# A change to a kernel

A Trainium2 kernel in Tile for eight cores. Each change is traced through the code before it is run; then its result is given, and at the end why.

## The inputs

From the reference program:

~~~python
kernel_name = 'mk_sandwich_d1_jaxref_r8_2a0493'
~~~

The reference program's inputs, by name, type and shape, before any split over the cores:

~~~text
L0_attn_x: bfloat16 [4, 512, 256]
L0_attn_Wq: bfloat16 [2048, 256]
L0_attn_Wkv: bfloat16 [256, 256]
L0_attn_Wkvh: bfloat16 [32, 256]
L0_attn_Wg: bfloat16 [32, 256]
L0_attn_Wout: bfloat16 [256, 2048]
L0_ffn_router: bfloat16 [256, 8]
L0_ffn_w_up_gate: bfloat16 [8, 256, 352]
L0_ffn_w_down: bfloat16 [8, 176, 256]
L0_ffn_shared_w_up_gate: bfloat16 [256, 1408]
L0_ffn_shared_w_down: bfloat16 [704, 256]
~~~

## The kernel

This version passes the check below.

~~~python
import numpy as np
import ml_dtypes
import concourse.bass as bass
import concourse.tile as tile
from concourse import mybir
BF = mybir.dt.bfloat16
F32 = mybir.dt.float32
AF = mybir.ActivationFunctionType
OP = mybir.AluOpType
AX = mybir.AxisListType
CAP = 640.0
ISQ = float(1.0 / np.sqrt(128.0))
def input_shard_spec():
    return {"L0_attn_x": (("core_a", "core_b"), None, None),
            "L0_attn_Wout": (None, ("core_a", "core_b", "hbm"))}
def _consts():
    inv = 10000.0 ** (-np.arange(0, 128, 2, dtype=np.float64) / 128)
    ang = np.arange(512)[None, :] * inv[:, None]
    cos = np.concatenate([np.cos(ang), np.cos(ang)], 0)
    sin = np.concatenate([-np.sin(ang), np.sin(ang)], 0)
    sel = np.zeros((128, 128))
    for e in range(8):
        sel[e, 16 * e:16 * e + 16] = 1.0
    tab = np.concatenate([cos, sin, sel], 1)
    coef = np.zeros((8, 128, 16))
    for p in range(8):
        for r in range(8):
            coef[p, :, r] = 1.0 if (r // 2) < (p // 2) else 0.0
            coef[p, :, 8 + r] = 1.0 if r == (p ^ 1) else 0.0
    f = lambda v: np.ascontiguousarray(v.astype(ml_dtypes.bfloat16))
    return f(tab), f(coef)
def kernel(tc: tile.TileContext, ins: dict, outs: list) -> None:
    nc = tc.nc
    tab, coef_np = _consts()
    tab_d = nc.inline_tensor(tab, name="rope_tab")
    coef_d = nc.inline_tensor(coef_np, name="coef_tab")
    x = ins["L0_attn_x"]
    out = outs[0]
    with tc.sbuf_pool(name="sb", bufs=1) as sb, tc.sbuf_pool(name="rot", bufs=3) as rot, \
            tc.psum_pool(name="ps", bufs=1) as ps, tc.manual_schedule():
        def T(shape, dt, name):
            return sb.tile(shape, dt, name=name)
        TAGBUFS = {"sa": 2, "sb": 1, "q": 1, "o": 3, "acc": 1}
        def bank(shape, dt, name, tag):
            return ps.tile(shape, dt, name=name, tag=tag, bufs=TAGBUFS[tag])
        def R(shape, dt, name):
            return rot.tile(shape, dt, name=name, tag=name)
        xk = T([128, 4, 256], BF, "xk")
        xr = x[0].rearrange("(j p) e -> p j e", p=128)
        nc.sync.dma_start(out=xk[:, 0:2, :], in_=xr[:, 0:2, :])
        nc.scalar.dma_start(out=xk[:, 2:4, :], in_=xr[:, 2:4, :])
        nc.scalar.preload_act_table_set("natural_log_exp_and_others")
        whg = T([64, 256], BF, "whg")
        wkv = T([128, 2, 256], BF, "wkv")
        nc.sync.dma_start(out=whg[0:32, :], in_=ins["L0_attn_Wg"][:, :])
        nc.scalar.dma_start(out=whg[32:64, :], in_=ins["L0_attn_Wkvh"][:, :])
        nc.sync.dma_start(out=wkv[:], in_=ins["L0_attn_Wkv"][:, :].rearrange("(b p) e -> p b e", p=128))
        cst = T([128, 1152], BF, "cst")
        wo = T([128, 2, 256], BF, "wo")
        wq = T([128, 16, 256], BF, "wq")
        for s in range(4):
            nc.sync.dma_start(out=wq[:, 4 * s:4 * s + 4, :],
                              in_=ins["L0_attn_Wq"][512 * s:512 * (s + 1), :].rearrange("(h p) e -> p h e", p=128))
            if s == 0:
                nc.sync.dma_start(out=cst[:], in_=tab_d[:, :])
                nc.sync.dma_start(out=wo[:], in_=ins["L0_attn_Wout"][:, :].rearrange("(b p) d -> p b d", p=128))
        cosk = cst[:, 0:512]
        sink = cst[:, 512:1024]
        sel = cst[0:8, 1024:1152]
        ones32 = T([128, 128], F32, "ones32")
        nc.vector.memset(ones32[:], 1.0)
        ones = T([128, 128], BF, "ones")
        nc.vector.memset(ones[:], 1.0)
        eps = T([128, 1], F32, "eps")
        nc.vector.memset(eps[:], 1e-5)
        ident = T([128, 128], BF, "ident")
        nc.gpsimd.affine_select(ident[:], ones[:], [[1, 128]], OP.is_equal, 0.0, base=0, channel_multiplier=-1)
        tri32 = T([128, 2, 128], F32, "tri32")
        nc.gpsimd.affine_select(tri32[:, 0, :], ones32[:], [[1, 128]], OP.is_gt, 0.0, base=0, channel_multiplier=-1)
        nc.gpsimd.affine_select(tri32[:, 1, :], ones32[:], [[1, 128]], OP.is_ge, 0.0, base=0, channel_multiplier=-1)
        cent = T([128, 2, 256], BF, "cent")
        nc.gpsimd.memset(cent[:], -1.0 / 256)
        for b in range(2):
            nc.gpsimd.tensor_scalar(cent[:, b, 128 * b:128 * (b + 1)], ident[:], 1.0, -1.0 / 256, OP.mult, OP.add)
        pid = nc.gpsimd.partition_id()
        c = pid % 2
        psel = T([128, 64], BF, "psel")
        nc.gpsimd.tensor_copy(psel[:].unsqueeze(2), ident[:].rearrange("p (i two) -> p i two", two=2)[:, :, bass.ds(c, 1)])
        mask = T([128, 64], BF, "mask")
        nc.gpsimd.tensor_copy(
            mask[:].unsqueeze(2), tri32[:, 1, :].rearrange("p (i two) -> p i two", two=2)[:, :, bass.ds(c, 1)])
        cq = T([128, 2, 256], BF, "cq")
        nc.gpsimd.tensor_copy(
            cq[:].unsqueeze(3), cst[:, 0:1024].rearrange("p (a i two) -> p a i two", a=2, two=2)[:, :, :, bass.ds(c, 1)])
        cosq, sinq = cq[:, 0, :], cq[:, 1, :]
        xq = T([128, 2, 256], BF, "xq")
        nc.gpsimd.dma_start(
            out=xq[:],
            in_=x[0].rearrange("(nb p two) e -> two p nb e", p=128, two=2)[bass.ds(c, 1)].rearrange("o p nb e -> p (o nb) e"))
        coef = T([128, 16], BF, "coef")
        nc.gpsimd.dma_start(out=coef[:], in_=coef_d[bass.ds(pid, 1), :, :].rearrange("o p f -> p (o f)"))
        vp = T([128, 4, 128], BF, "vp")
        vs = [T([128, 4, 130], BF, "vs%d" % h) for h in range(16)]
        for v in vs:
            nc.gpsimd.memset(v[:, :, 128:129], 1.0)
        wdum = T([128, 512], BF, "wdum")
        nc.vector.memset(wdum[:], 0.0)
        pt = []
        for i in range(4):
            p = T([128, 1280], BF, "pt%d" % i)
            nc.vector.memset(p[:, 256:320], 0.0)
            nc.vector.memset(p[:, 896:960], 0.0)
            pt.append(p)
        warm0 = bank([128, 512], F32, "warm", "acc")
        def dummy(n, tag=None):
            warm = warm0 if tag is None else bank([128, 512], F32, "warm", tag)
            for i in range(n):
                nc.tensor.matmul(warm[:], lhsT=wdum[:, 0:128], rhs=wdum[:], start=True, stop=True)
        wqT = [T([128, 2, 4, 128], BF, "wqT%d" % g) for g in range(4)]
        qrot = [T([128, 2, 256], BF, "qrot%d" % pr) for pr in range(8)]
        oTs = {}
        rl = T([128, 16, 2], F32, "rl")
        woT = T([128, 8, 512], BF, "woT")
        qstage = {}
        def wq_tr(g, tag):
            w_ps = bank([128, 2, 4, 128], BF, "wq_ps", tag)
            for hh in range(4):
                for k in range(2):
                    nc.tensor.transpose(w_ps[:, k, hh, :], wq[:, 4 * g + hh, 128 * k:128 * (k + 1)], ident[:])
            return w_ps
        def wq_ev(g, w_ps, eng):
            eng(wqT[g][:], w_ps[:])
        def q_proj(pr, tag="q"):
            q_ps = bank([128, 2, 256], F32, "q_ps", tag)
            for hh in range(2):
                for k in range(2):
                    nc.tensor.matmul(q_ps[:, hh, :], lhsT=wqT[pr // 2][:, k, 2 * (pr % 2) + hh, :], rhs=xqT[:, k, :],
                                     start=(k == 0), stop=(k == 1))
            q_sb = R([128, 2, 256], BF, "q_sb")
            nc.scalar.copy(q_sb[:], q_ps[:])
            q_sw = R([128, 2, 256], BF, "q_sw")
            nc.sync.dma_start(out=q_sw[0:64, :, :], in_=q_sb[64:128, :, :])
            nc.sync.dma_start(out=q_sw[64:128, :, :], in_=q_sb[0:64, :, :])
            qstage[pr] = (q_sb, q_sw)
        def q_rope(pr, add=nc.vector):
            bc = lambda t: t.unsqueeze(1).to_broadcast([128, 2, 256])
            q_sb, q_sw = qstage.pop(pr)
            qc = R([128, 2, 256], BF, "qc")
            nc.vector.tensor_tensor(qc[:], q_sb[:], bc(cosq), OP.mult)
            qs = R([128, 2, 256], BF, "qs")
            nc.vector.tensor_tensor(qs[:], q_sw[:], bc(sinq), OP.mult)
            add.tensor_tensor(qrot[pr][:], qc[:], qs[:], OP.add)
        def rstd(mv, n, name):
            rs = R([128, n], F32, "rs" + name)
            lnv = R([128, n], F32, "lnv" + name)
            nc.scalar.activation(lnv[:].unsqueeze(2), mv[:, :, 1:2], AF.Ln, bias=eps[:])
            nc.scalar.activation(rs[:], lnv[:], AF.Exp, scale=-0.5)
            return rs
        xl = T([128, 4, 256], BF, "xl")
        xkT = T([128, 2, 512], BF, "xkT")
        mvs, rss = [], []
        for half in range(2):
            st = R([128, 2, 6], F32, "stx")
            mv = R([128, 2, 2], F32, "mvx")
            for i in range(2):
                nc.vector.bn_stats(st[:, i, :], xk[:, 2 * half + i, :])
            for i in range(2):
                nc.vector.bn_aggr(mv[:, i, :], st[:, i, :])
            mvs.append(mv)
            rss.append(rstd(mv, 2, "x"))
        for j in range(4):
            nc.vector.tensor_scalar(xl[:, j, :], xk[:, j, :], mvs[j // 2][:, j % 2, 0:1], rss[j // 2][:, j % 2:j % 2 + 1],
                                    OP.subtract, OP.mult)
        dummy(7)
        wkvT_ps = bank([128, 2, 320], BF, "wkvT_ps", "sa")
        for k in range(2):
            nc.tensor.transpose(wkvT_ps[:, k, 256:320], whg[:, 128 * k:128 * (k + 1)], ident[0:64, 0:64])
            for b in range(2):
                nc.tensor.transpose(wkvT_ps[:, k, 128 * b:128 * (b + 1)], wkv[:, b, 128 * k:128 * (k + 1)], ident[:])
        wkvT = T([128, 2, 320], BF, "wkvT")
        nc.scalar.copy(wkvT[:], wkvT_ps[:])
        xT_ps = [bank([128, 2, 256], BF, "xT_ps%d" % i, "o" if i else "q") for i in range(2)]
        xq_ps = bank([128, 2, 256], F32, "xq_ps", "q")
        for j in range(4):
            for k in range(2):
                nc.tensor.transpose(xT_ps[j // 2][:, k, 128 * (j % 2):128 * (j % 2 + 1)], xl[:, j, 128 * k:128 * (k + 1)], ident[:])
            if j == 1:
                nc.scalar.copy(xkT[:, :, 0:256], xT_ps[0][:])
        nc.vector.tensor_copy(xkT[:, :, 256:512], xT_ps[1][:])
        for j in range(4):
            for k in range(2):
                nc.tensor.matmul(xq_ps[:, k, 64 * j:64 * j + 64], lhsT=xl[:, j, 128 * k:128 * (k + 1)], rhs=psel[:], start=True, stop=True)
        xqT = T([128, 2, 256], BF, "xqT")
        nc.scalar.copy(xqT[:], xq_ps[:])
        w0 = wq_tr(0, "sa")
        wq_ev(0, w0, nc.vector.tensor_copy)
        hd_ps = bank([128, 4, 64], F32, "hd_ps", "o")
        for j in range(4):
            for k in range(2):
                nc.tensor.matmul(hd_ps[:, j, :], lhsT=xkT[:, k, 128 * j:128 * (j + 1)], rhs=wkvT[:, k, 256:320],
                                 start=(k == 0), stop=(k == 1))
        ab = T([128, 4, 32], F32, "ab")
        nc.scalar.activation(ab[:], hd_ps[:, :, 0:32], AF.Abs)
        nc.scalar.activation(ab[:], ab[:], AF.Exp, scale=-1.0)
        nc.scalar.activation(ab[:], ab[:], AF.Ln, bias=ones32[:, 0:1])
        woTs = T([128, 512], BF, "woTs")
        woT_ps = bank([128, 2, 256], F32, "woT_ps", "o")
        for hh in range(2):
            for b in range(2):
                nc.tensor.matmul(woT_ps[:, hh, :], lhsT=wo[:, b, 128 * hh:128 * (hh + 1)], rhs=cent[:, b, :],
                                 start=(b == 0), stop=(b == 1))
        nc.vector.tensor_copy(woTs[:], woT_ps[:].rearrange("p a b -> p (a b)"))
        with tc.collective(replica_groups=[list(range(8))], shared_outs=[woT[:]], sems=1) as cc:
            (recv,) = cc.sems
            inc = cc.remote_dma_broadcast_einops(woT[:], woTs[:], remote_sem=recv, repeat="R p f -> S p R f")
            cc.wait_inc(recv, inc, acquire=[woT[:]])
        lf = T([128, 4, 32], F32, "lf")
        nc.vector.scalar_tensor_tensor(lf[:], hd_ps[:, :, 0:32], 0.0, ab[:], OP.min, OP.subtract)
        def prefix(dst, src, tri):
            nc.tensor.matmul(dst[:], lhsT=tri, rhs=src[:], start=True, stop=False, skip_group_check=True)
            for j in range(3):
                nc.tensor.matmul(dst[:, j + 1:4, :], lhsT=ones32[:], rhs=src[:, j:j + 1, :].to_broadcast([128, 3 - j, 32]),
                                 start=False, stop=(j == 2), skip_group_check=True)
        kp_ps = bank([128, 512], F32, "kp_ps", "sa")
        for k in range(2):
            nc.tensor.matmul(kp_ps[:], lhsT=wkvT[:, k, 0:128], rhs=xkT[:, k, :], start=(k == 0), stop=(k == 1))
        kc = T([128, 512], BF, "kc")
        ks = T([128, 512], BF, "ks")
        kr = T([128, 512], BF, "kr")
        nc.vector.tensor_tensor(kc[:], kp_ps[:], cosk, OP.mult)
        q0_ps = bank([128, 2, 256], F32, "q0_ps", "q")
        q0s_ps = bank([128, 2, 256], F32, "q0s_ps", "o")
        for hh in range(2):
            for k in range(2):
                nc.tensor.matmul(q0_ps[:, hh, :], lhsT=wqT[0][:, k, hh, :], rhs=xqT[:, k, :], start=(k == 0), stop=(k == 1))
        L_ps = bank([128, 4, 32], F32, "L_ps", "o")
        prefix(L_ps, lf, tri32[:, 0, :])
        ks_ps = bank([128, 512], F32, "ks_ps", "sa")
        for hf in range(2):
            for k in range(2):
                nc.tensor.matmul(ks_ps[64 * hf:64 * hf + 64, :], lhsT=wkvT[:, k, 64 - 64 * hf:128 - 64 * hf], rhs=xkT[:, k, :],
                                 start=(k == 0), stop=(k == 1))
        ce = T([128, 4, 32], F32, "ce")
        nc.scalar.activation(ce[:], L_ps[:], AF.Exp)
        q_proj(1, tag="acc")
        qc0 = R([128, 2, 256], BF, "qc")
        nc.vector.tensor_tensor(qc0[:], q0_ps[:], cosq.unsqueeze(1).to_broadcast([128, 2, 256]), OP.mult)
        av = T([128, 4, 32], F32, "av")
        nc.vector.tensor_tensor(av[:], ce[:], hd_ps[:, :, 32:64], OP.mult)
        kh_ps = bank([128, 4, 32], F32, "kh_ps", "o")
        for hh in range(2):
            for hf in range(2):
                for k in range(2):
                    nc.tensor.matmul(q0s_ps[64 * hf:64 * hf + 64, hh, :], lhsT=wqT[0][:, k, hh, 64 - 64 * hf:128 - 64 * hf],
                                     rhs=xqT[:, k, :], start=(k == 0), stop=(k == 1))
        prefix(kh_ps, av, tri32[:, 1, :])
        nc.vector.tensor_tensor(ks[:], ks_ps[:], sink, OP.mult)
        nc.vector.tensor_tensor(kr[:], kc[:], ks[:], OP.add)
        qs0 = R([128, 2, 256], BF, "qs")
        nc.vector.tensor_tensor(qs0[:], q0s_ps[:], sinq.unsqueeze(1).to_broadcast([128, 2, 256]), OP.mult)
        nc.gpsimd.tensor_tensor(qrot[0][:, 1, :], qc0[:, 1, :], qs0[:, 1, :], OP.add)
        nc.vector.tensor_tensor(qrot[0][:, 0, :], qc0[:, 0, :], qs0[:, 0, :], OP.add)
        khk = T([128, 4, 16], F32, "khk")
        nc.scalar.mul(khk[:], kh_ps[:, :, 0:16], ISQ)
        khv = T([128, 4, 16], F32, "khv")
        nc.vector.tensor_copy(khv[:], kh_ps[:, :, 16:32])
        def v_scale(h):
            for g in range(2):
                nc.gpsimd.tensor_tensor(vs[h][:, 2 * g:2 * g + 2, 0:128], vp[:, 2 * g:2 * g + 2, :],
                                        khv[:, 2 * g:2 * g + 2, h:h + 1].to_broadcast([128, 2, 128]), OP.mult)
        def scores(h):
            p = pt[h % 4]
            sa = bank([128, 448], F32, "sa", "sa")
            s2 = s2all[:, 256 * (h % 2):256 * (h % 2) + 192]
            dst = [sa[:, 0:256], sa[:, 256:448], s2[:, 0:128], s2[:, 128:192]]
            for j in range(4):
                nc.tensor.matmul(dst[j], lhsT=kr[:, 128 * j:128 * (j + 1)], rhs=qrot[h // 2][:, h % 2, 64 * j:256], start=True, stop=True)
            for j in range(4):
                nc.scalar.activation(p[:, 256 * j + 64 * j:256 * (j + 1)], dst[j], AF.Exp, scale=khk[:, j, h:h + 1])
        def mask_diag(h):
            diag = pt[h % 4][:].rearrange("p (j s) -> p j s", s=320)[:, :, 0:64]
            nc.vector.tensor_tensor(diag, diag, mask[:].unsqueeze(1).to_broadcast([128, 4, 64]), OP.mult)
        s2all = bank([128, 512], F32, "s2all", "sb")
        obank, osbs = {}, {}
        def pv(h, tag="o"):
            p = pt[h % 4]
            ob = bank([128, 512], F32, "o_ps", tag)
            o_ps = ob[:, 0:260].rearrange("p (a b) -> p a b", a=2)
            obank[h] = (o_ps, ob[:, 384:512].bitcast(BF).rearrange("p (a b) -> p a b", a=2))
            for nb in range(2):
                jm = 2 * nb + 2
                for j in range(jm):
                    nc.tensor.matmul(o_ps[:, nb, 0:129], lhsT=p[:, 256 * j + 128 * nb:256 * j + 128 * (nb + 1)],
                                     rhs=vs[h][:, j, 0:129], start=(j == 0), stop=(j == jm - 1))
        def pv_recip(h):
            nc.vector.reciprocal(rl[:, h, :].unsqueeze(2), obank[h][0][:, :, 128:129])
        def pv_norm(h):
            o_sb = R([128, 2, 128], BF, "o_sb")
            nc.vector.tensor_tensor(o_sb[:], obank[h][0][:, :, 0:128], rl[:, h, :].unsqueeze(2).to_broadcast([128, 2, 128]), OP.mult)
            osbs[h] = o_sb
        def o_tr(h):
            ot_ps = obank[h][1]
            o_sb = osbs.pop(h)
            for nb in range(2):
                nc.tensor.transpose(ot_ps[:, nb, :], o_sb[:, nb, :], ident[:])
            oT = R([128, 256], BF, "oT")
            nc.vector.tensor_copy(oT[:].rearrange("p (a b) -> p a b", a=2), ot_ps)
            oTs[h] = oT
        def w_out(h):
            oT = oTs.pop(h)
            for nb in range(2):
                nc.tensor.matmul(acc[:, nb, :], lhsT=oT[:, 128 * nb:128 * (nb + 1)],
                                 rhs=woT[:, h // 2, 256 * (h % 2):256 * (h % 2) + 256],
                                 start=(h == 0 and nb == 0), stop=(h == 15), skip_group_check=True)
        wrt = T([128, 2, 8], BF, "wrt")
        wsg = T([128, 2, 1472], BF, "wsg")
        nc.vector.memset(wsg[:, :, 1408:1472], 0.0)
        wgu = T([128, 2, 2, 8, 176], BF, "wgu")
        wgs = wgu[:].rearrange("p a k e (r c) -> p a k c (e r)", c=11)
        wsd = T([128, 6, 256], BF, "wsd")
        nc.vector.memset(wsd[64:128, 5, :], 0.0)
        wdn = T([128, 11, 256], BF, "wdn")
        wsg_r = ins["L0_ffn_shared_w_up_gate"][:, :].rearrange("(k p) m -> p k m", p=128)
        loads = [(wrt[:], ins["L0_ffn_router"][:, :].rearrange("(k p) e -> p k e", p=128)),
                 (wsg[:, 0, 0:1408], wsg_r[:, 0, :]), (wsg[:, 1, 0:1408], wsg_r[:, 1, :])]
        for k in range(2):
            for a in range(2):
                loads.append((wgu[:, a, k, :, :],
                              ins["L0_ffn_w_up_gate"][:, 128 * k:128 * (k + 1), 176 * a:176 * (a + 1)].rearrange("e p m -> p e m")))
        loads.append((wsd[:, 0:5, :], ins["L0_ffn_shared_w_down"][0:640, :].rearrange("(j p) d -> p j d", p=128)))
        loads.append((wsd[0:64, 5, :], ins["L0_ffn_shared_w_down"][640:704, :]))
        loads.append((wdn[:], ins["L0_ffn_w_down"][:, :, :].rearrange("e (r c) d -> (e r) c d", c=11)))
        trip = T([128, 128], BF, "trip")
        tri = T([128, 128], BF, "tri")
        ident32 = T([128, 128], F32, "ident32")
        wr32 = T([128, 2, 8], F32, "wr32")
        xmv = T([128, 2, 2], F32, "xmv")
        xs, vx = xmv[:, :, 0:1], xmv[:, :, 1:2]
        xqc = T([128, 2, 256], F32, "xqc")
        for it in range(16):
            inr = lambda h: 0 <= h < 16
            scores(it)
            if it == 0:
                vp_ps = bank([128, 4, 128], F32, "vp_ps", "acc")
                for j in range(4):
                    for k in range(2):
                        nc.tensor.matmul(vp_ps[:, j, :], lhsT=xkT[:, k, 128 * j:128 * (j + 1)], rhs=wkvT[:, k, 128:256],
                                         start=(k == 0), stop=(k == 1))
                nc.vector.tensor_copy(vp[:], vp_ps[:])
                v_scale(0)
            for h in range(1, 4) if it == 0 else range(it + 3, min(it + 4, 16)):
                v_scale(h)
            if it == 0:
                acc = bank([128, 2, 256], F32, "acc_o", "acc")
            if it in (0, 1, 2):
                wtr = wq_tr(it + 1, "o" if it else "q")
                wq_ev(it + 1, wtr, nc.vector.tensor_copy)
            prs = {1: (2, 3), 2: (4,), 3: (5,), 5: (6,), 7: (7,)}.get(it, ())
            rp = {0: 1, 2: 2, 4: 3, 5: 4, 7: 5, 9: 6, 11: 7}.get(it)
            rope = rp is not None
            if rope and rp == 1:
                q_rope(rp)
            if inr(it - 1):
                mask_diag(it - 1)
            if inr(it - 2):
                pv(it - 2)
                pv_recip(it - 2)
            if inr(it - 3):
                o_tr(it - 3)
            if inr(it - 2):
                pv_norm(it - 2)
            if rope and rp > 1:
                q_rope(rp, nc.gpsimd if rp in (4,) else nc.vector)
            for pr in prs:
                q_proj(pr, "o" if pr == 3 else "q")
            if it in (12, 13):
                xst = R([128, 6], F32, "xst")
                nc.vector.bn_stats(xst[:], xq[:, it - 12, :])
                nc.vector.bn_aggr(xmv[:, it - 12, :], xst[:])
            if inr(it - 4):
                w_out(it - 4)
            if loads:
                d_, s_ = loads.pop(0)
                nc.sync.dma_start(out=d_, in_=s_)
        nc.gpsimd.tensor_copy(ident32[:], ident[:])
        nc.gpsimd.tensor_copy(wr32[:], wrt[:])
        nc.gpsimd.tensor_copy(trip[:].unsqueeze(1), tri32[:, bass.ds(c, 1), :])
        nc.gpsimd.tensor_copy(tri[:], tri32[:, 0, :])
        nc.gpsimd.tensor_tensor(xqc[:], xq[:], xs.to_broadcast([128, 2, 256]), OP.subtract)
        pv(14, "q")
        mask_diag(15)
        pv_recip(14)
        o_tr(13)
        pv_norm(14)
        w_out(12)
        pv(15, "sa")
        w_out(13)
        rlf = rl[:].rearrange("p a b -> p (a b)")
        okb = T([128, 2, 32], BF, "okb")
        fl_ps = bank([128, 32], F32, "fl_ps", "sa")
        pv_recip(15)
        nc.vector.tensor_scalar(okb[:, 0, :], rlf, 1e30, None, OP.is_lt)
        nc.vector.tensor_scalar(okb[:, 1, :], rlf, 1e-30, None, OP.is_gt)
        pv_norm(15)
        o_tr(14)
        for nb in range(2):
            nc.tensor.matmul(fl_ps[0:1, :], lhsT=ones[:, 0:1], rhs=okb[:, nb, :], start=(nb == 0), stop=(nb == 1))
        fl32 = T([1, 32], F32, "fl32")
        fl = T([1, 1], F32, "fl")
        nc.scalar.activation(fl32[:], fl_ps[0:1, :], AF.Copy, accum_out=fl[:])
        o_tr(15)
        w_out(14)
        w_out(15)
        flag = nc.values_load(fl[0:1, 0:1].bitcast(mybir.dt.int32))
        with tc.If(flag != 0x46000000):
            bias = T([128, 4, 256], F32, "bias")
            nc.vector.memset(bias[:], -1e30)
            for j in range(4):
                nc.vector.tensor_scalar(bias[:, j, 64 * j:64 * j + 64], mask[:], 1e30, -1e30, OP.mult, OP.add)
                if j < 3:
                    nc.vector.memset(bias[:, j, 64 * j + 64:256], 0.0)
            nc.tensor.matmul(acc[:].rearrange("p a b -> p (a b)"), lhsT=wdum[:, 0:128], rhs=wdum[:], start=True, stop=False,
                             skip_group_check=True)
            qh = T([128, 256], BF, "qh")
            vh = T([128, 4, 130], BF, "vh")
            kh = T([128, 4], F32, "kh")
            wh = T([128, 256], BF, "wh")
            t = T([128, 4, 256], F32, "t")
            tm = T([128, 2, 256], F32, "tm")
            mm = T([128, 2], F32, "mm")
            dm = T([128, 2, 128], F32, "dm")
            pe = T([128, 4, 256], BF, "pe")
            rr = T([128, 2], F32, "rr")
            oo = T([128, 2, 128], BF, "oo")
            ot = T([128, 2, 128], BF, "ot")
            nc.gpsimd.memset(vh[:, :, 128:129], 1.0)
            qall = T([128, 16, 256], BF, "qall")
            for pr in range(8):
                nc.gpsimd.tensor_copy(qall[:, 2 * pr:2 * pr + 2, :], qrot[pr][:])
            with tc.For_i(0, 16) as h:
                nc.gpsimd.tensor_copy(qh[:].unsqueeze(1), qall[:, bass.ds(h, 1), :])
                nc.gpsimd.tensor_tensor(vh[:, :, 0:128], vp[:], khv[:, :, bass.ds(h, 1)].to_broadcast([128, 4, 128]), OP.mult)
                nc.gpsimd.tensor_copy(kh[:].unsqueeze(2), khk[:, :, bass.ds(h, 1)])
                nc.gpsimd.tensor_copy(wh[:].unsqueeze(1),
                                      woT[:].rearrange("p r (two e) -> p (r two) e", two=2)[:, bass.ds(h, 1), :])
                for jj in range(2):
                    s_ps = bank([128, 2, 256], F32, "s_ps", "sa")
                    for j in range(2):
                        nc.tensor.matmul(s_ps[:, j, :], lhsT=kr[:, 256 * jj + 128 * j:256 * jj + 128 * j + 128], rhs=qh[:], start=True, stop=True)
                        nc.vector.scalar_tensor_tensor(t[:, 2 * jj + j, :], s_ps[:, j, :], kh[:, 2 * jj + j:2 * jj + j + 1],
                                                       bias[:, 2 * jj + j, :], OP.mult, OP.add)
                nc.vector.tensor_tensor(tm[:], t[:, 0:2, :], t[:, 2:4, :], OP.max)
                nc.vector.tensor_tensor(tm[:, 0, :], tm[:, 0, :], tm[:, 1, :], OP.max)
                mt_ps = bank([128, 2, 128], F32, "mt_ps", "q")
                for nb in range(2):
                    nc.tensor.transpose(mt_ps[:, nb, :], tm[:, 0, 128 * nb:128 * nb + 128], ident32[:])
                nc.vector.tensor_reduce(mm[:].unsqueeze(2), mt_ps[:], AX.X, OP.max)
                nc.vector.tensor_tensor(dm[:], ident32[:].unsqueeze(1).to_broadcast([128, 2, 128]),
                                        mm[:].unsqueeze(2).to_broadcast([128, 2, 128]), OP.mult)
                mb_ps = bank([128, 256], F32, "mb_ps", "q")
                nc.tensor.matmul(mb_ps[:], lhsT=ones32[:], rhs=dm[:].rearrange("p a b -> p (a b)"), start=True, stop=True)
                nc.vector.tensor_tensor(t[:], t[:], mb_ps[:].unsqueeze(1).to_broadcast([128, 4, 256]), OP.subtract)
                nc.scalar.activation(pe[:], t[:], AF.Exp)
                of_ps = bank([128, 2, 130], F32, "of_ps", "o")
                for nb in range(2):
                    for j in range(4):
                        nc.tensor.matmul(of_ps[:, nb, 0:129], lhsT=pe[:, j, 128 * nb:128 * nb + 128], rhs=vh[:, j, 0:129],
                                         start=(j == 0), stop=(j == 3))
                nc.vector.reciprocal(rr[:].unsqueeze(2), of_ps[:, :, 128:129])
                nc.vector.tensor_tensor(oo[:], of_ps[:, :, 0:128], rr[:].unsqueeze(2).to_broadcast([128, 2, 128]), OP.mult)
                ott_ps = bank([128, 2, 128], BF, "ott_ps", "q")
                for nb in range(2):
                    nc.tensor.transpose(ott_ps[:, nb, :], oo[:, nb, :], ident[:])
                nc.vector.tensor_copy(ot[:], ott_ps[:])
                for nb in range(2):
                    nc.tensor.matmul(acc[:, nb, :], lhsT=ot[:, nb, :], rhs=wh[:], start=False, stop=False, skip_group_check=True)
        y = T([128, 2, 256], F32, "y")
        def stats(src, name):
            st = R([128, 6], F32, "st" + name)
            mv = R([128, 1, 2], F32, "mv" + name)
            nc.vector.bn_stats(st[:], src)
            nc.vector.bn_aggr(mv[:, 0, :], st[:])
            return mv, rstd(mv, 1, name)
        yc = [T([128, 256], F32, "yc%d" % nb) for nb in range(2)]
        x2T_ps = [bank([128, 2, 128], F32, "x2T_ps%d" % nb, "sa") for nb in range(2)]
        x2T = [T([128, 2, 128], BF, "x2T%d" % nb) for nb in range(2)]
        x2T32 = [T([128, 2, 128], F32, "x2T32%d" % nb) for nb in range(2)]
        dummy(10, "q")
        sta, mva, ra, cov, u, vy, ry = [[None] * 2 for _ in range(7)]
        def a_stats(nb):
            sta[nb] = R([128, 6], F32, "sta")
            nc.vector.bn_stats(sta[nb][:], acc[:, nb, :])
        def a_aggr(nb):
            mva[nb] = R([128, 1, 2], F32, "mva")
            nc.vector.bn_aggr(mva[nb][:, 0, :], sta[nb][:])
            ra[nb] = rstd(mva[nb], 1, "a")
        def a_cov(nb):
            cov[nb] = R([128, 1], F32, "cov")
            junk = R([128, 256], BF, "junk")
            nc.vector.scalar_tensor_tensor(junk[:], acc[:, nb, :], 2.0 / 256, xqc[:, nb, :], OP.mult, OP.mult, accum_out=cov[nb][:])
        def y_u(nb):
            u[nb] = R([128, 1], F32, "u")
            nc.vector.scalar_tensor_tensor(u[nb][:], mva[nb][:, 0, 1:2], ra[nb][:], cov[nb][:], OP.mult, OP.add)
        def y_var(nb):
            vy[nb] = R([128, 1, 2], F32, "vy")
            nc.vector.scalar_tensor_tensor(vy[nb][:, 0, 1:2], u[nb][:], ra[nb][:], vx[:, nb, :], OP.mult, OP.add)
            ry[nb] = rstd(vy[nb], 1, "y")
        def y_c(nb):
            nc.vector.scalar_tensor_tensor(yc[nb][:], acc[:, nb, :], ra[nb][:], xqc[:, nb, :], OP.mult, OP.add)
        def x2_mm(nb):
            dg = R([128, 128], F32, "dg")
            nc.vector.tensor_scalar(dg[:], ident32[:], ry[nb][:], None, OP.mult)
            for k in range(2):
                nc.tensor.matmul(x2T_ps[nb][:, k, :], lhsT=yc[nb][:, 128 * k:128 * (k + 1)], rhs=dg[:], start=True, stop=True)
        def x2_ev(nb):
            nc.vector.tensor_copy(x2T[nb][:], x2T_ps[nb][:])
        a_stats(0)
        a_aggr(0)
        a_cov(0)
        a_stats(1)
        y_u(0)
        a_aggr(1)
        y_var(0)
        a_cov(1)
        y_c(0)
        y_u(1)
        x2_mm(0)
        dummy(1, "q")
        y_var(1)
        y_c(1)
        nc.scalar.preload_act_table_set("silu_and_others")
        x2_mm(1)
        for nb in range(2):
            x2_ev(nb)
            nc.vector.tensor_copy(x2T32[nb][:], x2T_ps[nb][:])
        for nb in range(2):
            nc.gpsimd.tensor_tensor(y[:, nb, :], yc[nb][:], xs[:, nb, :].to_broadcast([128, 256]), OP.add)
        hs = [[T([128, 2, 128], BF, "hs%d_%d" % (i, nb)) for i in range(3)] for nb in range(2)]
        hr = [[T([128, 2, 128], BF, "hr%d_%d" % (i, nb)) for i in range(6)] for nb in range(2)]
        wbc = T([128, 256], BF, "wbc")
        gtags = ["o", "sa", "o", "q", "sa", "o"]
        gn = [0]
        def gate_up(nb, chunks, lhs):
            gu = bank([128, 2, 2, 128], F32, "gu", gtags[gn[0] % 6])
            gn[0] += 1
            for i, ch in enumerate(chunks):
                for a in range(2):
                    for k in range(2):
                        nc.tensor.matmul(gu[:, i, a, :], lhsT=lhs(a, k, ch), rhs=x2T[nb][:, k, :], start=(k == 0), stop=(k == 1))
            n = len(chunks)
            sg = R([128, 2, 128], BF, "sg")
            nc.scalar.activation(sg[:, 0:n, :], gu[:, 0:n, 0, :], AF.Silu)
            return gu[:, 0:n, 1, :], sg[:, 0:n, :]
        def shared(nb, p):
            up, sg = gate_up(nb, (2 * p, 2 * p + 1), lambda a, k, ch: wsg[:, k, 704 * a + 128 * ch:704 * a + 128 * ch + 128])
            nc.vector.tensor_tensor(hs[nb][p][:], sg, up, OP.mult)
        def wbc_b(nb, n):
            return wbc[:, 128 * nb:128 * (nb + 1)].unsqueeze(1).to_broadcast([128, n, 128])
        def routed(nb, p, scaled):
            n = 2 if p < 5 else 1
            up, sg = gate_up(nb, range(2 * p, 2 * p + n), lambda a, k, ch: wgs[:, a, k, ch, :])
            if scaled:
                nc.vector.tensor_tensor(sg, sg, wbc_b(nb, n), OP.mult)
            nc.vector.tensor_tensor(hr[nb][p][:, 0:n, :], sg, up, OP.mult)
        def scale(nb, p, eng):
            n = 2 if p < 5 else 1
            eng.tensor_tensor(hr[nb][p][:, 0:n, :], hr[nb][p][:, 0:n, :], wbc_b(nb, n), OP.mult)
        def down_s(nb):
            for jc in range(6):
                nc.tensor.matmul(accf[nb][:], lhsT=hs[nb][jc // 2][:, jc % 2, :], rhs=wsd[:, jc, :], start=(jc == 0), stop=False)
        def down_r(nb, order):
            for p in order:
                for ch in range(2 * p, min(2 * p + 2, 11)):
                    nc.tensor.matmul(accf[nb][:], lhsT=hr[nb][p][:, ch % 2, :], rhs=wdn[:, ch, :], start=False,
                                     stop=(p == order[-1] and ch in (2 * p + 1, 10)))
        shared(0, 0)
        shared(0, 1)
        lg_ps = bank([128, 2, 8], F32, "lg_ps", "o")
        for nb in range(2):
            for k in range(2):
                nc.tensor.matmul(lg_ps[:, nb, :], lhsT=x2T32[nb][:, k, :], rhs=wr32[:, k, :],
                                 start=(k == 0), stop=(k == 1))
        lg = T([128, 2, 8], F32, "lg")
        nc.vector.tensor_copy(lg[:], lg_ps[:])
        top = T([128, 2, 8], F32, "top")
        for nb in range(2):
            nc.vector.max(top[:, nb, :], lg[:, nb, :])
        selm = T([128, 2, 8], BF, "selm")
        nc.vector.tensor_tensor(selm[:], lg[:], top[:, :, 1:2].to_broadcast([128, 2, 8]), OP.is_ge)
        every = T([128, 8, 16], BF, "every")
        with tc.collective(replica_groups=[list(range(8))], shared_outs=[every[:]], sems=1) as cc:
            (recv,) = cc.sems
            inc = cc.remote_dma_broadcast_einops(every[:], selm[:].rearrange("p a b -> p (a b)"), remote_sem=recv, repeat="R p f -> S p R f")
            cc.wait_inc(recv, inc, acquire=[every[:]])
        selp = T([128, 2, 8], BF, "selp")
        def capacity():
            nc.gpsimd.tensor_copy(selp[:].rearrange("p a b -> p (a b)").unsqueeze(1).unsqueeze(1),
                                  every[:].rearrange("p (b two) f -> p b two f", two=2)[:, bass.ds(pid // 2, 1), bass.ds(1 - c, 1), :])
            wev = T([128, 8, 16], BF, "wev")
            nc.gpsimd.tensor_tensor(wev[:], every[:], coef[:, 0:8].unsqueeze(2).to_broadcast([128, 8, 16]), OP.mult)
            for n in (4, 2, 1):
                nc.gpsimd.tensor_tensor(wev[:, 0:n, :], wev[:, 0:n, :], wev[:, n:2 * n, :], OP.add)
            pos_ps = bank([128, 2, 8], F32, "pos_ps", "o")
            flat = pos_ps[:].rearrange("p a b -> p (a b)")
            kw = dict(stop=False, skip_group_check=True)
            nc.tensor.matmul(pos_ps[:], lhsT=tri[:], rhs=selm[:], start=True, **kw)
            nc.tensor.matmul(pos_ps[:, 1, :], lhsT=ones[:], rhs=selm[:, 0, :], start=False, **kw)
            for a in range(2):
                nc.tensor.matmul(pos_ps[:], lhsT=ones[:], rhs=wev[:, 0, 8 * a:8 * a + 8].unsqueeze(1).to_broadcast([128, 2, 8]),
                                 start=False, **kw)
            nc.tensor.matmul(pos_ps[:, 1, :], lhsT=ones[:], rhs=selp[:, 0, :], start=False, **kw)
            nc.tensor.matmul(pos_ps[:], lhsT=trip[:], rhs=selp[:], start=False, stop=True, skip_group_check=True)
            cwk = T([128, 2, 8], BF, "cwk")
            nc.vector.scalar_tensor_tensor(cwk[:], pos_ps[:], CAP, cw[:], OP.is_lt, OP.mult)
            return cwk
        def combine_t(cwk):
            cwT_ps = bank([8, 256], BF, "cwT_ps", "o")
            for nb in range(2):
                nc.tensor.transpose(cwT_ps[:, 128 * nb:128 * (nb + 1)], cwk[:, nb, :], ident[:])
            cwT = T([8, 256], BF, "cwT")
            nc.vector.tensor_copy(cwT[:], cwT_ps[:])
            return cwT
        def combine_b(cwT):
            wbc_ps = bank([128, 256], F32, "wbc_ps", "o")
            nc.tensor.matmul(wbc_ps[:], lhsT=sel, rhs=cwT[:], start=True, stop=True)
            nc.vector.tensor_copy(wbc[:], wbc_ps[:])
        shared(0, 2)
        routed(0, 0, False)
        routed(0, 1, False)
        th = T([128, 2, 1], F32, "th")
        nc.gpsimd.tensor_tensor(th[:], top[:, :, 0:1], top[:, :, 1:2], OP.subtract)
        nc.scalar.activation(th[:], th[:], AF.Tanh, scale=0.5)
        w2 = T([128, 2, 1], F32, "w2")
        nc.gpsimd.tensor_scalar(w2[:], th[:], -0.5, 0.5, OP.mult, OP.add)
        first = T([128, 2, 8], F32, "first")
        nc.vector.tensor_tensor(first[:], lg[:], top[:, :, 0:1].to_broadcast([128, 2, 8]), OP.is_ge)
        cw = T([128, 2, 8], F32, "cw")
        nc.gpsimd.tensor_tensor(cw[:], selm[:], w2[:].to_broadcast([128, 2, 8]), OP.mult)
        nc.gpsimd.tensor_tensor(first[:], first[:], th[:].to_broadcast([128, 2, 8]), OP.mult)
        nc.gpsimd.tensor_tensor(cw[:], cw[:], first[:], OP.add)
        for p in range(2, 6):
            routed(0, p, False)
        accf = [bank([128, 256], F32, "accf%d" % nb, "sb" if nb else "acc") for nb in range(2)]
        for p in range(3):
            shared(1, p)
        cwk = capacity()
        routed(1, 0, False)
        cwT = combine_t(cwk)
        routed(1, 1, False)
        combine_b(cwT)
        down_s(0)
        for p in (0, 1):
            scale(0, p, nc.gpsimd)
        for p in (2, 3, 4, 5):
            scale(0, p, nc.vector)
        for p in (0, 1):
            scale(1, p, nc.gpsimd)
        routed(1, 2, True)
        down_r(0, (2, 3, 4, 5, 0, 1))
        for p in (3, 4, 5):
            routed(1, p, True)
        down_s(1)
        down_r(1, (0, 1, 2, 3, 4, 5))
        half = T([128, 1], F32, "half")
        nc.gpsimd.memset(half[:], -0.5)
        z = T([128, 2, 256], F32, "z")
        zo = T([128, 2, 256], BF, "zo")
        out_r = out.rearrange("b (nb p two) e -> nb p b two e", p=128, two=2)
        allz = [T([128, 8, 256], BF, "allz%d" % nb) for nb in range(2)]
        for nb in range(2):
            st = R([128, 6], F32, "stf")
            mv = R([128, 2], F32, "mvf")
            rs = R([128, 1], F32, "rsf")
            nc.vector.bn_stats(st[:], accf[nb][:])
            nc.vector.bn_aggr(mv[:], st[:])
            nc.gpsimd.tensor_tensor(rs[:], mv[:, 1:2], eps[:], OP.add)
            nc.gpsimd.tensor_tensor(rs[:], rs[:], half[:], OP.pow)
            nc.vector.tensor_scalar(z[:, nb, :], accf[nb][:], mv[:, 0:1], None, OP.subtract)
            nc.vector.scalar_tensor_tensor(zo[:, nb, :], z[:, nb, :], rs[:], y[:, nb, :], OP.mult, OP.add)
            with tc.collective(replica_groups=[list(range(8))], shared_outs=[allz[nb][:]], sems=1) as cc:
                inc = cc.remote_dma_broadcast_einops(allz[nb][:], zo[:, nb, :], remote_sem=cc.sems[0], repeat="R p f -> S p R f")
                cc.wait_inc(cc.sems[0], inc, acquire=[allz[nb][:]])
            for hf in range(2):
                eng = nc.sync if hf == 0 or nb == 0 else nc.scalar
                eng.dma_start(out=out_r[nb][:, 2 * hf:2 * hf + 2, :, :],
                              in_=allz[nb][:, 4 * hf:4 * hf + 4, :].rearrange("p (b two) e -> p b two e", two=2))
~~~

## The check

Each version is built for the chip and then run in the instruction-level simulator with its race detector on. The run must end, and the outputs must be finite and agree with the reference within bounds. A version can fail by a data race, a semaphore race, a deadlock, NaN or inf, wrong values, a read of memory that it has not written, or a refusal by the build. The simulator fills memory that was never written with NaN and refuses most reads of bytes that still belong to an earlier tile. Tile gives a tile its slot at its first write; tiles of one tag take their slots in the order in which the code first writes them, while other ready work may be reordered; a deadlock over slots is found when the kernel is built. The race detector takes semaphore waits and drains, with what follows from them, as order. Queue order serves between TensorE's matmuls and transposes, except in the row-tile case below; on another engine it does not order a compute instruction's write after an earlier compute instruction's read, whatever the distance. It also counts as data races, when nothing orders them, two engines on one PSUM bank and 32-partition quadrant, reads included; two matmuls from different row tiles of one tiling mode into one bank and quadrant; and two Pool instructions in which different Q7 cores both read or both write the same 16 partitions, the cores being counted from each operand's start partition. A wait on an engine's compute instruction covers its earlier compute instructions. Most reads of SBUF or PSUM bytes last written under another tensor's name are refused, padding included.

## Change 1, to the kernel above

~~~diff
--- before.py
+++ after.py
@@ -529,16 +529,12 @@
         y_var(1)
         y_c(1)
         nc.scalar.preload_act_table_set("silu_and_others")
-        x2_mm(1)
-        for nb in range(2):
-            x2_ev(nb)
-            nc.vector.tensor_copy(x2T32[nb][:], x2T_ps[nb][:])
         for nb in range(2):
             nc.gpsimd.tensor_tensor(y[:, nb, :], yc[nb][:], xs[:, nb, :].to_broadcast([128, 256]), OP.add)
         hs = [[T([128, 2, 128], BF, "hs%d_%d" % (i, nb)) for i in range(3)] for nb in range(2)]
         hr = [[T([128, 2, 128], BF, "hr%d_%d" % (i, nb)) for i in range(6)] for nb in range(2)]
         wbc = T([128, 256], BF, "wbc")
-        gtags = ["o", "sa", "o", "q", "sa", "o"]
+        gtags = ["o", "q", "o", "sa", "o", "sa"]
         gn = [0]
         def gate_up(nb, chunks, lhs):
             gu = bank([128, 2, 2, 128], F32, "gu", gtags[gn[0] % 6])
@@ -551,8 +547,10 @@
             sg = R([128, 2, 128], BF, "sg")
             nc.scalar.activation(sg[:, 0:n, :], gu[:, 0:n, 0, :], AF.Silu)
             return gu[:, 0:n, 1, :], sg[:, 0:n, :]
+        def lhs_s(a, k, ch):
+            return wsg[:, k, 704 * a + 128 * ch:704 * a + 128 * ch + 128]
         def shared(nb, p):
-            up, sg = gate_up(nb, (2 * p, 2 * p + 1), lambda a, k, ch: wsg[:, k, 704 * a + 128 * ch:704 * a + 128 * ch + 128])
+            up, sg = gate_up(nb, (2 * p, 2 * p + 1), lhs_s)
             nc.vector.tensor_tensor(hs[nb][p][:], sg, up, OP.mult)
         def wbc_b(nb, n):
             return wbc[:, 128 * nb:128 * (nb + 1)].unsqueeze(1).to_broadcast([128, n, 128])
@@ -573,8 +571,13 @@
                 for ch in range(2 * p, min(2 * p + 2, 11)):
                     nc.tensor.matmul(accf[nb][:], lhsT=hr[nb][p][:, ch % 2, :], rhs=wdn[:, ch, :], start=False,
                                      stop=(p == order[-1] and ch in (2 * p + 1, 10)))
-        shared(0, 0)
-        shared(0, 1)
+        x2_ev(0)
+        nc.vector.tensor_copy(x2T32[0][:], x2T_ps[0][:])
+        sh = gate_up(0, (0, 1), lhs_s)
+        x2_mm(1)
+        x2_ev(1)
+        nc.vector.tensor_copy(x2T32[1][:], x2T_ps[1][:])
+        nc.vector.tensor_tensor(hs[0][0][:], sh[1], sh[0], OP.mult)
         lg_ps = bank([128, 2, 8], F32, "lg_ps", "o")
         for nb in range(2):
             for k in range(2):
@@ -593,37 +596,35 @@
             inc = cc.remote_dma_broadcast_einops(every[:], selm[:].rearrange("p a b -> p (a b)"), remote_sem=recv, repeat="R p f -> S p R f")
             cc.wait_inc(recv, inc, acquire=[every[:]])
         selp = T([128, 2, 8], BF, "selp")
+        wev = T([128, 8, 16], BF, "wev")
+        wsum = T([128, 16], BF, "wsum")
         def capacity():
             nc.gpsimd.tensor_copy(selp[:].rearrange("p a b -> p (a b)").unsqueeze(1).unsqueeze(1),
                                   every[:].rearrange("p (b two) f -> p b two f", two=2)[:, bass.ds(pid // 2, 1), bass.ds(1 - c, 1), :])
-            wev = T([128, 8, 16], BF, "wev")
-            nc.gpsimd.tensor_tensor(wev[:], every[:], coef[:, 0:8].unsqueeze(2).to_broadcast([128, 8, 16]), OP.mult)
-            for n in (4, 2, 1):
-                nc.gpsimd.tensor_tensor(wev[:, 0:n, :], wev[:, 0:n, :], wev[:, n:2 * n, :], OP.add)
+            nc.vector.tensor_tensor(wev[:], every[:], coef[:, 0:8].unsqueeze(2).to_broadcast([128, 8, 16]), OP.mult)
+            with nc.allow_low_precision("counts up to 8"):
+                nc.vector.tensor_reduce(wsum[:], wev[:].rearrange("p r f -> p f r"), AX.X, OP.add)
+        def positions():
             pos_ps = bank([128, 2, 8], F32, "pos_ps", "o")
             flat = pos_ps[:].rearrange("p a b -> p (a b)")
             kw = dict(stop=False, skip_group_check=True)
             nc.tensor.matmul(pos_ps[:], lhsT=tri[:], rhs=selm[:], start=True, **kw)
             nc.tensor.matmul(pos_ps[:, 1, :], lhsT=ones[:], rhs=selm[:, 0, :], start=False, **kw)
             for a in range(2):
-                nc.tensor.matmul(pos_ps[:], lhsT=ones[:], rhs=wev[:, 0, 8 * a:8 * a + 8].unsqueeze(1).to_broadcast([128, 2, 8]),
+                nc.tensor.matmul(pos_ps[:], lhsT=ones[:], rhs=wsum[:, 8 * a:8 * a + 8].unsqueeze(1).to_broadcast([128, 2, 8]),
                                  start=False, **kw)
             nc.tensor.matmul(pos_ps[:, 1, :], lhsT=ones[:], rhs=selp[:, 0, :], start=False, **kw)
             nc.tensor.matmul(pos_ps[:], lhsT=trip[:], rhs=selp[:], start=False, stop=True, skip_group_check=True)
             cwk = T([128, 2, 8], BF, "cwk")
             nc.vector.scalar_tensor_tensor(cwk[:], pos_ps[:], CAP, cw[:], OP.is_lt, OP.mult)
             return cwk
-        def combine_t(cwk):
-            cwT_ps = bank([8, 256], BF, "cwT_ps", "o")
+        def combine(cwk):
+            wbc_ps = bank([128, 256], F32, "wbc_ps", "o")
             for nb in range(2):
-                nc.tensor.transpose(cwT_ps[:, 128 * nb:128 * (nb + 1)], cwk[:, nb, :], ident[:])
-            cwT = T([8, 256], BF, "cwT")
-            nc.vector.tensor_copy(cwT[:], cwT_ps[:])
-            return cwT
-        def combine_b(cwT):
-            wbc_ps = bank([128, 256], F32, "wbc_ps", "o")
-            nc.tensor.matmul(wbc_ps[:], lhsT=sel, rhs=cwT[:], start=True, stop=True)
+                nc.tensor.matmul(wbc_ps[:, 128 * nb:128 * (nb + 1)], lhsT=cwk[:, nb, :].unsqueeze(2).to_broadcast([128, 8, 16]),
+                                 rhs=ident[:], start=True, stop=True)
             nc.vector.tensor_copy(wbc[:], wbc_ps[:])
+        shared(0, 1)
         shared(0, 2)
         routed(0, 0, False)
         routed(0, 1, False)
@@ -641,41 +642,38 @@
         for p in range(2, 6):
             routed(0, p, False)
         accf = [bank([128, 256], F32, "accf%d" % nb, "sb" if nb else "acc") for nb in range(2)]
-        for p in range(3):
-            shared(1, p)
-        cwk = capacity()
-        routed(1, 0, False)
-        cwT = combine_t(cwk)
-        routed(1, 1, False)
-        combine_b(cwT)
+        capacity()
+        shared(1, 0)
+        shared(1, 1)
+        cwk = positions()
+        shared(1, 2)
+        combine(cwk)
         down_s(0)
-        for p in (0, 1):
-            scale(0, p, nc.gpsimd)
         for p in (2, 3, 4, 5):
             scale(0, p, nc.vector)
         for p in (0, 1):
-            scale(1, p, nc.gpsimd)
-        routed(1, 2, True)
+            scale(0, p, nc.gpsimd)
         down_r(0, (2, 3, 4, 5, 0, 1))
-        for p in (3, 4, 5):
-            routed(1, p, True)
-        down_s(1)
-        down_r(1, (0, 1, 2, 3, 4, 5))
         half = T([128, 1], F32, "half")
         nc.gpsimd.memset(half[:], -0.5)
         z = T([128, 2, 256], F32, "z")
         zo = T([128, 2, 256], BF, "zo")
         out_r = out.rearrange("b (nb p two) e -> nb p b two e", p=128, two=2)
         allz = [T([128, 8, 256], BF, "allz%d" % nb) for nb in range(2)]
-        for nb in range(2):
+        def norm(nb):
             st = R([128, 6], F32, "stf")
-            mv = R([128, 2], F32, "mvf")
-            rs = R([128, 1], F32, "rsf")
+            mv = R([128, 1, 2], F32, "mvf")
             nc.vector.bn_stats(st[:], accf[nb][:])
-            nc.vector.bn_aggr(mv[:], st[:])
-            nc.gpsimd.tensor_tensor(rs[:], mv[:, 1:2], eps[:], OP.add)
-            nc.gpsimd.tensor_tensor(rs[:], rs[:], half[:], OP.pow)
-            nc.vector.tensor_scalar(z[:, nb, :], accf[nb][:], mv[:, 0:1], None, OP.subtract)
+            nc.vector.bn_aggr(mv[:, 0, :], st[:])
+            if nb:
+                rs = rstd(mv, 1, "f")
+            else:
+                rs = R([128, 1], F32, "rsp")
+                nc.gpsimd.tensor_tensor(rs[:], mv[:, 0, 1:2], eps[:], OP.add)
+                nc.gpsimd.tensor_tensor(rs[:], rs[:], half[:], OP.pow)
+            nc.vector.tensor_scalar(z[:, nb, :], accf[nb][:], mv[:, 0, 0:1], None, OP.subtract)
+            return rs
+        def send(nb, rs):
             nc.vector.scalar_tensor_tensor(zo[:, nb, :], z[:, nb, :], rs[:], y[:, nb, :], OP.mult, OP.add)
             with tc.collective(replica_groups=[list(range(8))], shared_outs=[allz[nb][:]], sems=1) as cc:
                 inc = cc.remote_dma_broadcast_einops(allz[nb][:], zo[:, nb, :], remote_sem=cc.sems[0], repeat="R p f -> S p R f")
@@ -684,3 +682,12 @@
                 eng = nc.sync if hf == 0 or nb == 0 else nc.scalar
                 eng.dma_start(out=out_r[nb][:, 2 * hf:2 * hf + 2, :, :],
                               in_=allz[nb][:, 4 * hf:4 * hf + 4, :].rearrange("p (b two) e -> p b two e", two=2))
+        rs0 = norm(0)
+        routed(1, 0, True)
+        send(0, rs0)
+        for p in range(1, 6):
+            routed(1, p, True)
+        nc.scalar.preload_act_table_set("natural_log_exp_and_others")
+        down_s(1)
+        down_r(1, (0, 1, 2, 3, 4, 5))
+        send(1, norm(1))
~~~

### Trace

1. The hunks, in order.
 - x2 block: `x2_mm(1)`, the `x2_ev` loop and the `x2T32` copies leave their place. `gtags` becomes o, q, o, sa, o, sa.
 - `lhs_s` replaces the lambda, with the same indices.
 - The two `shared` calls become: evict x2T[0], `gate_up(0, (0, 1), lhs_s)`, `x2_mm(1)`, evict x2T[1], multiply into `hs[0][0]`. Touches tags "sa" and "o".
 - `capacity` is split. `wev` moves to VectorE, a `tensor_reduce` into the new `wsum` replaces the tree, and `positions` holds the matmuls.
 - `combine` replaces two transposes, `cwT` and the `sel` matmul. `shared(0, 1)` moves after these definitions.
 - The second half is reordered, and routed(1, 0..5) is all scaled directly.
 - The tail becomes `norm` and `send`, with `rstd` for nb=1, tags "rsp" and "lnvf", and a table preload.

2. x2 block. Does anything read x2T[1] or x2T32[1] before it is written? `gate_up(0, ...)` reads `x2T[nb]` with nb=0, written by `x2_ev(0)` just above. `lg_ps` reads both x2T32 tiles and comes after both copies. The first nb=1 gate is `shared(1, 0)`, far later. Closed.

3. Can the interleave lock VectorE against TensorE? VectorE order: x2_ev(0), x2T32[0], dg for nb=1, x2_ev(1), x2T32[1], hs[0][0]. TensorE order: x2 matmuls(0), dummy, gate 0, x2 matmuls(1), lg. Gate 0 needs only x2T[0]. The nb=1 matmuls need `yc[1]`, written by `y_c(1)`, and dg, which needs `ry[1]` from `y_var(1)`; both precede. x2_ev(1) needs the nb=1 matmuls, which need nothing later on VectorE. No cycle.

4. Does the held pair `sh` survive? `sg` is a rotating tag with three buffers, and no other `sg` is made before `hs[0][0]` reads it. `up` is gate 0's "o" bank; the next "o" tile, lg_ps, takes another of the three slots. ScalarE and VectorE both read gate 0's bank, but the multiply consumes `sg`, so it follows the Silu. The PSUM collision rule in the Trainium skill covers read against read too, and that data dependency separates these two.

5. Slot walk for the gates (index modulo 6):
 - gu0 o, lg o, gu1 q, gu2 o, gu3 sa, gu4 o, gu5 sa, gu6 o, gu7 q, gu8 o.
 - gu9 sa, gu10 o, pos o, gu11 sa, wbc o, then gu12 o, gu13 q, gu14 o, gu15 sa, gu16 o, gu17 sa.
 - "sa" has two slots, held by x2T_ps[0] and [1]. gu3 takes the first after the x2T32[0] copy and gu5 the second; both copies come earlier.
 - gu1 on "q" follows the one-matmul dummy, which has no reader.
 - gu4 needs gu0's slot: its last reader is hs[0][0], ahead of it. In the middle, gu10 needs an "o" slot whose occupant (gu4) has its multiply issued earlier.
 - At the end, gu17 needs gu11's slot, read by the `shared(1, 2)` multiply.
 Every waiter depends on earlier instructions only. `accf` 0 goes into "acc" after acc_o, whose last read is `y_c(1)`; `accf` 1 goes into "sb" after s2all. No deadlock over slots.

6. `capacity` on VectorE. Who writes `every` before the new reader? The remote broadcast, with `cc.wait_inc(recv, inc, acquire=[every[:]])`, which orders readers of that tile; `woT` is acquired the same way and read by TensorE. `coef` comes from a DMA before the head loop. Both inputs start at partition 0, so no quadrant problem arises. VectorE then stalls for the peers' `selm`, yet each core sends `selm` before reaching this point, so no cross-core cycle forms.

7. The reduction. `wev[:].rearrange("p r f -> p f r")` is [128, 16, 8]; X is the innermost, r. The result is [128, 16], the shape of `wsum`. The old tree summed r into `wev[:, 0, :]`, so the meaning is the same. Terms are 0 or 1, at most 8 in total, exact in bf16. The bf16 output is wrapped in `nc.allow_low_precision`, the guard for the builder's check. The other `tensor_reduce` passes a 3-D output with a trailing 1; this one passes 2-D. The printed lines show no requirement for the trailing 1, so a small doubt about builder acceptance remains.

8. `positions` reads `wsum[:, 8a:8a+8]` broadcast to [128, 2, 8]. Its start=True matmul covers the whole pos tile and the others add, so every addressed column has its written-bit set. `cw` is last written in the block before the `range(2, 6)` loop, before the call. `selp` is written in `capacity`, earlier. Closed.

9. `combine`. lhsT is `cwk[:, nb, :].unsqueeze(2).to_broadcast([128, 8, 16])`: K=128 tokens, M=8·16=128 with inner step 0. The output at row 16e+r, column t is cwk[t, e]. The old `sel` row e had ones in 16e..16e+15, giving the same wbc. Both operands are bf16 and the output fp32, 1024 bytes, one bank. Does the second `start=True` harm the first half? The Trainium skill says first_mm clears bits and not data over the bank; nothing accumulates there, so the first 128 columns stay. Is a two-dimensional stationary pattern legal? An operand has step/count pairs per dim, and step 0 names partition values repeatedly without leaving dim 0. No printed line forbids it, though it is the only lhsT with two free dims.

10. Scaling. hr[0][2..5] are scaled on VectorE and hr[0][0..1] on GpSimd, once each, before `down_r(0, (2, 3, 4, 5, 0, 1))`. `wbc` is written once in `combine`, ahead of all. For nb=1 all six go through `scaled`, and no `scale(1, ...)` remains, so there is no double scaling. `hr[1][5]` has one chunk, and chunk 10 reads index 0. The stop flag for order ending in 1 falls on ch=3, and for order ending in 5 on ch=10.

11. Tail. norm(0): `mv` is [128, 1, 2] and `mv[:, 0, 1:2]` is [128, 1]; the GpSimd add and pow work on SBUF, `half` being set just before. norm(1): `rstd(mv, 1, "f")` indexes `mv[:, :, 1:2]`, which is [128, 1, 1] and matches `lnv[:].unsqueeze(2)`. Tag "rsf" is now used only by rstd, and "rsp" is separate. The Ln/Exp table is preloaded after the last Silu on ScalarE, so the order fits.

12. send(0) now comes before routed(1, 1). `y` is written by GpSimd before the gates. `allz0` and `allz1` are separate tiles with a separate `sems=1` each. Does dropping GpSimd's pow for nb=1 remove a needed order? send(1) uses its own semaphore and buffer, and its data depends on norm(1) and `y`. The two sync stores wait on acquired allz0, and nothing later feeds back. accf[0]'s readers and the routed gates sit on different banks.

13. Space grows by `wsum` and two small rotating tags, and the larger `cwT` goes, so no sum is due.

14. Weighing: no read precedes its writer, no slot cycle appears, and the arithmetic is equivalent. The riskiest new access is the broadcast lhsT in `combine`, closed by the 128-by-128 index mapping; next is the 2-D reduce output under `allow_low_precision`. The forecast is a pass, with a builder refusal as the leftover possibility.

Verdict before the run: it passes the check (chance of passing: 82 in 100).

### Result

The version was refused by the build.

~~~text
AssertionError: matmul: the stationary operand (lhsT) lowers to [[16, 128], [1, 8], [0, 16]], which must be a [K, M] pattern with exactly one free dimension (got 3 dims including the partition dim); slice or rearrange lhsT so its free dims merge (the compiler back end: "RHS AP can only have one free dimension")
~~~

## Why change 1 failed

Another version passed the same check. Against the failing version:

~~~diff
--- before.py
+++ after.py
@@ -615,13 +615,14 @@
                                  start=False, **kw)
             nc.tensor.matmul(pos_ps[:, 1, :], lhsT=ones[:], rhs=selp[:, 0, :], start=False, **kw)
             nc.tensor.matmul(pos_ps[:], lhsT=trip[:], rhs=selp[:], start=False, stop=True, skip_group_check=True)
-            cwk = T([128, 2, 8], BF, "cwk")
-            nc.vector.scalar_tensor_tensor(cwk[:], pos_ps[:], CAP, cw[:], OP.is_lt, OP.mult)
+            cwk = T([128, 2, 8, 16], BF, "cwk")
+            rep16 = lambda t: t.unsqueeze(3).to_broadcast([128, 2, 8, 16])
+            nc.vector.scalar_tensor_tensor(cwk[:], rep16(pos_ps[:]), CAP, rep16(cw[:]), OP.is_lt, OP.mult)
             return cwk
         def combine(cwk):
             wbc_ps = bank([128, 256], F32, "wbc_ps", "o")
             for nb in range(2):
-                nc.tensor.matmul(wbc_ps[:, 128 * nb:128 * (nb + 1)], lhsT=cwk[:, nb, :].unsqueeze(2).to_broadcast([128, 8, 16]),
+                nc.tensor.matmul(wbc_ps[:, 128 * nb:128 * (nb + 1)], lhsT=cwk[:, nb, :, :].rearrange("p e r -> p (e r)"),
                                  rhs=ident[:], start=True, stop=True)
             nc.vector.tensor_copy(wbc[:], wbc_ps[:])
         shared(0, 1)
~~~

The builder rejects the stationary operand in `combine`: `lhsT=cwk[:, nb, :].unsqueeze(2).to_broadcast([128, 8, 16])`. `cwk` is `T([128, 2, 8], BF, "cwk")`, so a partition row holds 16 elements. The slice for one `nb` lowers to partition step 16 count 128, then [1, 8], then [0, 16] for the broadcast. A step of 1 over 8 followed by a step of 0 over 16 cannot merge into one step and count, so two free dimensions remain. The rule, stated by the message, is that lhsT must be a [K, M] pattern with exactly one free dimension; it counts "3 dims including the partition dim".

The repair stores the repetition instead of expressing it by a zero step. `cwk` becomes `T([128, 2, 8, 16], BF, "cwk")`, and VectorE's `scalar_tensor_tensor` writes all 16 copies, with the zero steps now on its inputs through `rep16`. The slice `cwk[:, nb, :, :].rearrange("p e r -> p (e r)")` is then 128 consecutive elements, one free dimension, and output row 16e+r still receives cwk[t, e]. This cures the fault rather than silencing the check. The broadcasts that stand on `rhs` in the matmuls of `positions` remain in the passing version, so in these matmuls only lhsT is affected.

On a chip. The build refuses this version, so no program exists and nothing reaches a chip.

The trace in hindsight. Step 9 reached the exact operand and asked whether a two-dimensional stationary pattern is legal. It closed with "No printed line forbids it, though it is the only lhsT with two free dims", resting on the absence of a rule and on the general step/count description of operands. Step 14 then called it closed by the "128-by-128 index mapping", which shows the values are right, not that the operand lowers.

The observation was itself the evidence. Every other lhsT, such as `wkvT[:, k, 0:128]`, has one free run, or merges into one: `wgs[:, a, k, ch, :]` merges e and r through its rearrange. The other matmuls that take a broadcast, in `prefix` and `positions`, have it on `rhs`. Lowering the new slice by hand gives [1, 8], [0, 16], which do not merge.

Step 7's doubt about the 2-D reduce output was unfounded: that line is unchanged in the passing version.

To carry over. When a change puts a broadcast or rearranged view on a matmul's lhsT, lower it to step/count pairs and check that its free dimensions merge into one; a zero-step repeat inside a stepping dimension does not, even though rhs takes broadcasts with two free dimensions in this kernel.
